# A change to a kernel

A Trainium2 kernel in raw Bass. Each change is traced through the code before it is run; then its result is given, and at the end why.

## The inputs

The reference program's inputs, by name, type and shape:

~~~text
L0_attn_a_x: float32 [2, 2048, 128]
L0_attn_a_Wq: float32 [128, 128]
L0_attn_a_bq: float32 [128]
L0_attn_a_Wk: float32 [128, 128]
L0_attn_a_bk: float32 [128]
L0_attn_a_Wv: float32 [128, 128]
L0_attn_a_bv: float32 [128]
L0_attn_a_Wo: float32 [128, 128]
L0_attn_a_bo: float32 [128]
L0_attn_b_W_up: float32 [128, 128]
L0_attn_b_W_v: float32 [128, 128]
L0_attn_b_W_proj: float32 [128, 128]
L0_attn_b_identity: float32 [128]
L0_attn_b_W_scan_raw: float32 [128, 128]
L0_ffn_Wg: float32 [128, 16]
L0_ffn_w1: float32 [16, 128, 512]
L0_ffn_w2: float32 [16, 512, 128]
~~~

## The kernel

This version passes the check below. Parts that the changes do not touch are left out, as marked.

~~~python
import concourse.bass as bass
from concourse import mybir
from contextlib import ExitStack
fp32 = mybir.dt.float32
bf16 = mybir.dt.bfloat16
i32 = mybir.dt.int32
ALU = mybir.AluOpType
ACT = mybir.ActivationFunctionType
AX = mybir.AxisListType
P = 128
B, T, D = 2, 2048, 128
N = B * T
H = 16
HD = D // H
NT = N // P
EPS = 1e-5
MASKED = -1e30
LEAST = -3e38
# ... lines 19 to 23 left out
ROW = D + 2 + D
# ... lines 25 to 27 left out
SC = 4
CW = N // SC // P
POLAR = [SPREAD] * 13 + [SETTLE] * 3
class Steps:
    def __init__(self, engine, semaphore, base=0):
        self.engine, self.semaphore, self.base, self.n = engine, semaphore, base, 0
    def then(self, instruction):
        self.n += 1
        instruction.then_inc(self.semaphore, 1)
        self.engine.wait_ge(self.semaphore, self.base + self.n)
# ... lines 38 to 45 left out
def finish_stats(nc, steps, st, tmp, mean, var):
# ... lines 47 to 54 left out
    return nc.vector.scalar_tensor_tensor(out=var, in0=dd, scalar=0.25, in1=m2, op0=ALU.mult, op1=ALU.add)
def project(nc, c, x, Wq, bq, Wk, bk, Wv, bv, Wo, bo, Wscan, q_parts, k_parts):
    CH = 512
    NCH = N // CH
    TC = CH // P
    NB = NT // B
    with ExitStack() as cx:
        def sb(name, shape, dt=fp32):
            return cx.enter_context(nc.sbuf_tensor(name, shape, dt))
        def ps(name, shape=(P, CH)):
            return cx.enter_context(nc.psum_tensor(name, list(shape), fp32))
        sem = stage_semaphores(nc, cx, "project_")
# ... lines 67 to 86 left out
        w_loaded, b_loaded, made = sem("w_loaded"), sem("b_loaded"), sem("made")
# ... lines 88 to 96 left out
        block = cx.enter_context(nc.Block())
        x_t = x.rearrange("(i p) d -> p i d", p=P)
        @block.sync
        def _(sp):
            for ch in range(NCH):
                sp.dma_start(c.X[:, ch * TC:(ch + 1) * TC, :], x_t[:, ch * TC:(ch + 1) * TC, :])\
# ... lines 103 to 108 left out
            sp.dma_start(bv_rows[:], bv.rearrange("(a d) -> a d", a=1).broadcast_to([P, D])).then_inc(b_loaded, 16)
            sp.dma_start(c.bo_rows[:], bo.rearrange("(a d) -> a d", a=1).broadcast_to([P, D])).then_inc(b_loaded, 16)
            for ch in range(NCH):
                k = ch % 4
                sp.wait_ge(lo_dve, ch + 1)
                sp.wait_ge(lo_pool, ch + 3)
                for a, dst in enumerate((q_parts, k_parts)):
                    sp.dma_start(dst.rearrange("a p t -> p a t")[:, :, ch * CH:(ch + 1) * CH], parts[k][:, a, :, :])\
                      .then_inc(stored[k], 16)
            for k in range(4):
# ... lines 119 to 147 stand in the diff
                pool.wait_ge(rstd_done, ch // (NCH // B) + 1)
                sl = (slice(None), bass.ds(ch * TC, TC))
                pool.wait_ge(xT_in_psum, ch + 1)
                nc.gpsimd.tensor_tensor(centred[u][:], c.X[sl], mean[sl].unsqueeze(2).broadcast_to([P, TC, D]),
                                        ALU.subtract).then_inc(centred_done, 1)
                pool.wait_ge(centred_done, ch + 1)
                nc.gpsimd.tensor_tensor(xn[u][:], centred[u][:], rstd[sl].unsqueeze(2).broadcast_to([P, TC, D]),
                                        ALU.mult).then_inc(xn_ready, 1)
            def last_part(ch, k):
                pool.wait_ge(mid_done, ch * 2 + 2)
                nc.gpsimd.tensor_tensor(parts[k][:, 1, 2, :], rest[k % 2][:, 1, :], parts[k][:, 1, 1, :], ALU.subtract)\
                  .then_inc(lo_pool, 1)
            normalise(0, 0)
            normalise(1, 1)
            for ch in range(NCH):
                if ch + 2 < NCH:
                    normalise(ch + 2, ch % 2)
                last_part(ch, ch % 4)
        @block.vector
        def _(dve):
            dve.sem_inc(v_done, 2)
            steps = Steps(dve, stat_steps)
            for b in range(B):
                half = slice(b * NB, (b + 1) * NB)
                dve.wait_ge(x_loaded[b], 16 * NCH // B)
                with dve.Fori(b * NB // 8, (b + 1) * NB // 8) as k:
                    for i in range(8):
                        nc.vector.bn_stats(st[:, bass.ds(k * 8 + i, 1), :], c.X[:, bass.ds(k * 8 + i, 1), :])\
# ... lines 176 to 179 left out
                nc.vector.reciprocal(rstd[:, half], std[:, half]).then_inc(rstd_done, 1)
# ... lines 181 to 185 left out
            with dve.Fori(0, NCH // 4) as it:
                for k in range(4):
                    ch, u = it * 4 + k, k % 2
                    dve.wait_ge(lo_pool, ch + 1)
                    for a in range(2):
                        dve.wait_ge(full_done, ch * 2 + a + 5)
                        nc.vector.tensor_tensor(rest[u][:, a, :], full[u][:, a, :], parts[k][:, a, 0, :], ALU.subtract)\
# ... lines 193 to 195 left out
                        if a == 0:
                            dve.wait_ge(mid_done, ch * 2 + 1)
                            nc.vector.tensor_tensor(parts[k][:, a, 2, :], rest[u][:, a, :], parts[k][:, a, 1, :],
                                                    ALU.subtract).then_inc(lo_dve, 1)
                    dve.wait_ge(v_in_psum, ch + 3)
                    nc.vector.tensor_tensor(c.V[:, :, bass.ds(ch, 1), :, :].rearrange("p h c i d -> p (c i) h d"),
                                            psV[u][:].rearrange("p (i h d) -> p i h d", i=TC, h=H),
                                            bv_rows[:].rearrange("p (h d) -> p h d", h=H).unsqueeze(1)
                                            .broadcast_to([P, TC, H, HD]), ALU.add).then_inc(v_done, 1)
            dve.wait_ge(norm_act, 2)
            nc.vector.reciprocal(norm[:, 2:3], norm[:, 1:2]).then_inc(norm_dve, 1)
            dve.wait_ge(norm_dve, 1)
            nc.vector.tensor_scalar(c.S[:, 0, :], c.S_nat[:], norm[:, 2:3], None, ALU.mult).then_inc(norm_dve, 1)
# ... lines 209 to 212 left out
        def _(act):
            act.sem_inc(xT_copied, 2)
            act.sem_inc(full_done, 4)
            act.sem_inc(rest_done, 4)
# ... lines 217 to 225 left out
            with act.Fori(0, NCH // 4) as it:
                for k in range(4):
# ... lines 228 to 230 left out
                    nc.scalar.activation(xnT[u][:], psT[u][:], ACT.Copy).then_inc(xT_copied, 1)
# ... lines 232 to 239 left out
        @block.tensor
        def _(pe):
            pe.sem_inc(xT_in_psum, 2)
            pe.sem_inc(v_in_psum, 2)
            pe.sem_inc(lo_pool, 2)
            for k in range(4):
                pe.sem_inc(stored[k], 32)
            pe.wait_ge(made, 7)
            pe.wait_ge(w_loaded, 80)
            for m in range(4):
                last = nc.tensor.transpose(psT[0][:, m * D:(m + 1) * D], W_nat[:, m, :], c.ident[:])
# ... lines 251 to 255 left out
            with pe.Fori(0, NCH // 4) as it:
                for k in range(4):
# ... lines 258 to 260 left out
                    for i in range(TC):
                        last = nc.tensor.transpose(psT[u][:, i * P:(i + 1) * P], xn[u][:, i, :], c.ident[:])
# ... lines 263 to 275 left out
            nc.tensor.transpose(psT[0][:, 0:D], c.S[:, 0, :], c.ident[:]).then_inc(norm_pe, 1)
def constants(nc, cx, c):
    def sb(name, shape, dt=fp32):
        return cx.enter_context(nc.sbuf_tensor(name, shape, dt))
    c.ident = sb("ident", [P, P])
    c.ident_b = sb("ident_b", [P, P], bf16)
    c.X = sb("X", [P, NT, D])
# ... lines 283 to 285 left out
    c.A_out = c.front[:].rearrange("p (i s d) -> p i s d", i=NT // B, s=B * H)
    c.v2 = c.front[:].rearrange("p (c j d) -> p c j d", c=SC, j=CW)
    c.weight = sb("weight", [P, NT, E_])
    c.token = sb("token", [P, NT])
    c.trash = sb("trash", [P, NT])
    c.up_to = sb("up_to", [P, P])
    c.ones = sb("ones", [P, P])
    c.restart = sb("restart", [P, E_, JQ])
    c.w1 = sb("w1", [P, KEPT, F])
# ... lines 295 to 301 stand in the diff
    c.blank = sb("blank", [P, ROW])
    c.S_nat = sb("S_nat", [P, D])
def attend(nc, c, q_parts, k_parts, max_dram, dispatched, w1):
    NH = B * H
    NQ = T // P
    G = 4
    QW = T // G
    SCALE = HD ** -0.5
    R = 3
    HALF = P // 2
    PROWS = 6 * HD
    ROWS = PROWS + 2
    UNROLL = 2 * R
    VW = HD + 1
    GP = G // 2
    DIAGONALS = ((4,), (2, 2), (1, 1, 2), (1, 1, 1, 1))
    STEPS, MAXES = [], []
    for g in range(G):
        kts, diagonal_kts = list(range(4 * g)), list(range(4 * g, 4 * g + 4))
        tiles = [(i, ck) for ck in range(g) for i in range(4 * g, 4 * g + 4)]
        diagonal_tiles = [(i, g) for i in range(4 * g + 3, 4 * g - 1, -1)]
        for count in DIAGONALS[g]:
            for own, below, order in ((kts, diagonal_kts, STEPS), (tiles, diagonal_tiles, MAXES)):
                batch = [own.pop(0) for _ in range(4 - count)] + [below.pop(0) for _ in range(count)]
                order += [(g, kt) for kt in batch] if order is STEPS else batch
    NS = len(STEPS)
    NBATCH = NS // 4
# ... lines 329 to 341 stand in the diff
        def ps(name, shape=(P, 512), dt=fp32):
            return cx.enter_context(nc.psum_tensor(name, list(shape), dt))
        sem = stage_semaphores(nc, cx, "attend_")
        Q = [sb(f"Qs{r}", [P, T], bf16) for r in range(R)]
        K = [sb(f"Ks{r}", [P, T], bf16) for r in range(R)]
        Vp = [sb(f"Vp{r}", [P, NQ, VW + 32]) for r in range(R)]
        probs = sb("probs", [P, 12, QW])
        probs0 = sb("probs0", [P, 4, QW])
        chunk_max = [sb(f"chunk_max{r}", [P, NQ, 4]) for r in range(R)]
        neg_max = [sb(f"neg_max{r}", [P, 2, NQ // 2]) for r in range(R)]
# ... lines 352 to 358 stand in the diff
        ps_o = ps("ps_o")
        ps_misc = ps("ps_misc")
        comb3 = ps_misc[:, 0:NQ * VW].rearrange("p (i w) -> p i w", w=VW)
        comb5 = ps_misc[:, 0:NQ * VW].rearrange("p (g o t w) -> p g o t w", g=GP, o=2, w=VW)
        rows_ps = ps_misc[0:NQ, 256:256 + P // 2].bitcast(bf16)
        stacks_loaded = [sem(f"stacks_loaded{r}") for r in range(R)]
        max_rows_loaded = [[sem(f"max_rows_loaded{r}{f}") for f in range(2)] for r in range(R)]
        max_rows_stored = [sem(f"max_rows_stored{f}") for f in range(2)]
# ... lines 367 to 376 stand in the diff
            section(-1, -1, 2, 1, False, True)
            section(0, 0, 0, 0, True, True)
            with engine.Fori(0, (NH - 2) // UNROLL) as it:
                for u in range(1, UNROLL + 1):
                    section(it * UNROLL + u, it * 2 + u // R, u % R, u % 2, True, True)
            section(NH - 1, (NH - 1) // R, (NH - 1) % R, (NH - 1) % 2, True, False)
        def rows_of(p, n):
            return slice(p * HALF, p * HALF + n)
        def following(j, r):
            return (j + 1, 0) if r == R - 1 else (j, r + 1)
        def preceding(j, r):
            return (j - 1, R - 1) if r == 0 else (j, r - 1)
        def wait(engine, semaphore, value):
            if not isinstance(value, int) or value > 0:
                engine.wait_ge(semaphore, value)
        def reads(s, name, nxt=True):
            if not isinstance(s, int) or s > 0:
                order = ["rows1", "comb", "rows0", "end"]
                if not nxt:
                    order.remove("rows0")
                return s * 3 + order.index(name)
            return ["rows0 of head 0", "rows1", "rows0", "end"].index(name) if s == 0 else 0
        @block.sync
        def _(sp):
            def load(s, j, r, p):
                rows, cols = bass.ds(s % H * HD, HD), bass.ds(s // H * T, T)
                for stack, parts, order in ((Q[r], q_parts, (0, 0, 0, 1, 1, 2)), (K[r], k_parts, (0, 1, 2, 0, 1, 0))):
                    for row, a in enumerate(order):
                        sp.dma_start(stack[p * HALF + row * HD:p * HALF + (row + 1) * HD, :], parts[a, rows, cols])\
                          .then_inc(stacks_loaded[r], 16)
            def place_max_rows(s, j, r, p, f):
                if f:
                    sp.wait_ge(misc_read, reads(s, "rows1") + 1)
                else:
                    sp.wait_ge(misc_read, reads(s - 1, "rows0") + 1)
# ... lines 412 to 414 left out
                sp.dma_start(Q[r][p * HALF + PROWS:p * HALF + ROWS, f * T // 2:(f + 1) * T // 2],
                             max_dram[f].rearrange("(a i) q -> a (i q)", a=2)).then_inc(max_rows_loaded[r][f], 16)
            BLANK = 2 * N // NH
            def blank_slots(s):
                sp.dma_start(dispatched[bass.ds(s * BLANK, BLANK), :].rearrange("(p j) w -> p j w", p=P),
                             c.blank[:].unsqueeze(1).broadcast_to([P, BLANK // P, ROW])).then_inc(blanked, 16)
            def section(s, j, r, p):
                place_max_rows(s, j, r, p, 1)
                if not isinstance(s, int) or s < NH - 2:
                    sp.wait_ge(scored, s * NS)
                    load(s + 2, *following(*following(j, r)), p)
                blank_slots(s)
                if not isinstance(s, int) or s < NH - 1:
# ... lines 428 to 430 left out
            sp.wait_ge(made, FILLED)
            for r in range(R):
                for p in range(2):
                    sp.dma_start(K[r][p * HALF + PROWS:p * HALF + ROWS, :], ones_row[:]).then_inc(ones_loaded, 16)
# ... lines 435 to 441 left out
            place_max_rows(1, 0, 1, 1, 0)
            with sp.Fori(0, (NH - 2) // UNROLL - 1) as it:
                for u in range(1, UNROLL + 1):
                    section(it * UNROLL + u, it * 2 + u // R, u % R, u % 2)
            for s in range(NH - 1 - UNROLL, NH):
                section(s, s // R, s % R, s % 2)
            sp.wait_ge(blanked, 16 * NH)
            sp.wait_ge(w1_loaded, 16 * KEPT // 2)
            sp.wait_ge(moe_made, 8)
# ... lines 451 to 457 stand in the diff
            for t in Vp:
                nc.gpsimd.memset(t[:, :, VW + HD:VW + HD + 1], 1.0).then_inc(made, 1)
            pool.wait_ge(made, n + R)
            assert (n, n + R) == (FILLED, MADE)
            nc.gpsimd.memset(c.blank[:], 0.0).then_inc(blank_made, 1)
            pool.wait_ge(blank_made, 1)
            nc.gpsimd.memset(c.blank[:, D:D + 1], float(N)).then_inc(blank_made, 1)
            nc.gpsimd.tensor_tensor(c.X[:], c.X[:], c.bo_rows[:].unsqueeze(1).broadcast_to([P, NT, D]), ALU.add)
            nc.gpsimd.memset(c.restart[:], 1.0).then_inc(moe_made, 1)
            nc.gpsimd.memset(c.up_to[:], 1.0).then_inc(moe_made, 1)
            nc.gpsimd.memset(c.ones[:], 1.0).then_inc(moe_made, 1)
            nc.gpsimd.iota(c.weight[:], pattern=[[0, NT], [-1, E_]], base=E_, channel_multiplier=0,
                           allow_small_or_imprecise_dtypes=True).then_inc(moe_made, 1)
            for t, base in ((c.token, 0), (c.trash, 2 * N)):
                nc.gpsimd.iota(t[:], pattern=[[P, NT]], base=base, channel_multiplier=1,
                               allow_small_or_imprecise_dtypes=True).then_inc(moe_made, 1)
            pool.wait_ge(moe_made, 6)
# ... lines 475 to 531 stand in the diff
                wait(act, max_rows_stored[f], s * 16)
                nc.scalar.activation(max_rows[f][:], rows_ps, ACT.Copy).then_inc(misc_read, 1)
            def copy_groups(s, gp):
                batches = s * NBATCH + (GROUP_END[2 * gp + 1] + 1)
# ... lines 536 to 541 stand in the diff
                    return
                first = isinstance(s, int) and s == 0
                for n in range(NBATCH):
                    wait(act, pv_done, s * NBATCH + (1 - NBATCH if n == 0 else n - 3 if n <= 3 else n - 2))
                    for q in range(4):
                        k = 4 * n + q
                        g, kt = STEPS[k]
                        q0 = max(0, kt - 4 * g) * P
# ... lines 550 to 555 stand in the diff
                        copy_rows(s, j, r, 1)
                        if not first:
                            copy_groups(s - 1, GP - 1)
                    if n == GROUP_END[1] + 1:
# ... lines 560 to 565 stand in the diff
            def score(s, j, r, p, k):
# ... lines 567 to 604 stand in the diff
                            pe.wait_ge(ones_loaded, 32 * R)
                        pe.wait_ge(max_rows_loaded[r][0], j * 16 + 16)
                    if k == 12:
                        pe.wait_ge(max_rows_loaded[r][1], j * 16 + 16)
                    wait(pe, exp_done, s * NS + (k - 2))
                if nxt:
                    if k == 0:
                        pe.wait_ge(stacks_loaded[r1], j1 * 192 + 192)
                    pe.wait_ge(max_reduced, (s + 1) * NS + (AHEAD + k - 2))
                if exp:
# ... lines 615 to 627 stand in the diff
                odd = g % 2 == 1
                first, last_batch = (any(STEPS[4 * n + q][1] == kt for q in range(4)) for kt in (0, 4 * g + 3))
                if first and not odd:
                    wait(pe, o_copied, s * GP + g // 2)
                cols = slice(0, 32) if odd else slice(VW, VW + 32)
                for q in range(4):
                    kt = STEPS[4 * n + q][1]
                    q0 = max(0, kt - 4 * g) * P if n else 0
                    src = probs[:, n % 3 * 4 + q, q0:] if n else probs0[:, q, :]
                    last = nc.tensor.matmul(ps_o[32 * q:32 * q + 32, q0:], Vp[r][:, kt, cols], src,
                                            start=first and not odd, stop=last_batch and odd)
                last.then_inc(pv_done, 1)
            def combine(s, gp, tiles):
                pe.wait_ge(o_copied, s * GP + (gp + 1))
                for t in tiles:
                    last = nc.tensor.matmul(comb5[:, gp, :, t, :], O_sb[gp][:, t * P:(t + 1) * P],
                                            c.select[:].rearrange("p (o w) -> p o w", o=2), start=True, stop=True)
# ... lines 645 to 651 stand in the diff
                first = isinstance(s, int) and s == 0
                j1, r1 = following(j, r)
                def misc(name):
                    wait(pe, misc_read, reads(s, name, nxt))
                if not exp:
                    if k == TURN_FIRST:
                        turn_rows(0, 0, 0)
                    return
                if k == TURN_SECOND:
                    misc("rows1")
                    turn_rows(s, r, 1)
                    if not first:
                        products(s - 1, (r - 1) % R, NBATCH - 1)
                elif k % 4 == MIDDLE:
                    products(s, r, k // 4 - 1)
                if k in COMBINE_LAST and not first:
                    misc("comb")
                    combine(s - 1, GP - 1, range(0, 2) if k == COMBINE_LAST[0] else range(2, 4))
                if k == TURN_FIRST and nxt:
                    misc("rows0")
                    turn_rows(s + 1, r1, 0)
                if k in COMBINE_FIRST:
                    misc("end")
                    combine(s, 0, range(0, 2) if k == COMBINE_FIRST[0] else range(2, 4))
            def section(s, j, r, p, exp, nxt):
                for k in range(NS):
                    scores(s, j, r, p, k, exp, nxt)
                    between(s, j, r, k, exp, nxt)
            sections(pe, section)
            products(NH - 1, (NH - 1) % R, NBATCH - 1)
            pe.wait_ge(misc_read, reads(NH - 1, "end", False))
            combine(NH - 1, GP - 1, range(4))
def moe(nc, c, name, source, Wg, w1, w2, dispatched, first_row, routed, polar_steps):
    J = NT
    TC = 4
    NCH = J // TC
    CQ = NCH // QUARTERS
    S2 = CAP // P
    FT = F // P
    with ExitStack() as cx:
        def sb(n, shape, dt=fp32):
            return cx.enter_context(nc.sbuf_tensor(f"{name}_{n}", shape, dt))
        def ps(n, shape):
            return cx.enter_context(nc.psum_tensor(f"{name}_{n}", shape, fp32))
        sem = stage_semaphores(nc, cx, f"{name}_")
# ... lines 697 to 702 left out
        rows = sb("rows", [P, J, ROW])
        x = rows[:, :, D + 2:]
# ... lines 705 to 730 left out
        wg_loaded, made, filled = sem("wg_loaded"), sem("made"), sem("filled")
# ... lines 732 to 737 left out
        chosen, exp_done, counts_in_psum, counted = (sem(n) for n in ("chosen", "exp_done", "counts_in_psum", "counted"))
# ... lines 739 to 746 left out
        block = cx.enter_context(nc.Block())
        def wait(engine, semaphore, value):
            if value > 0:
                engine.wait_ge(semaphore, value)
# ... lines 751 to 778 left out
        def _(pool):
            nc.gpsimd.memset(onehot[:, 0, :], 0.0).then_inc(made, 1)
            nc.gpsimd.tensor_copy(rows[:, :, D], c.token[:]).then_inc(made, 1)
            for step in polar_ident:
                nc.gpsimd.tensor_scalar(polar_ident[step][:], c.ident[:], step[0], None, ALU.mult).then_inc(polar_made, 1)
            pool.wait_ge(made, 2)
            for q in range(QUARTERS):
# ... lines 786 to 788 left out
                for j in range(q * JQ, (q + 1) * JQ):
                    pool.indirect_dma_start(dispatched, bass.IndirectOffsetOnAxis(ap=slot_i[:, j:j + 1], axis=0),
                                            rows[:, j, :], None).then_inc(scattered, 16)
# ... lines 792 to 803 left out
        def _(dve):
            steps = Steps(dve, steps_done)
            def statistics(q):
                for ch in chunks_of(q):
                    tiles = slice(ch * TC, (ch + 1) * TC)
                    dve.wait_ge(a_out_in_psum, ch + 1)
                    nc.vector.tensor_tensor(x[:, tiles, :], psY[ch % 2][:].rearrange("p (i d) -> p i d", d=D),
                                            c.X[:, tiles, :], ALU.add).then_inc(x_ready, 1)
# ... lines 812 to 819 left out
            def normalise(q):
                dve.wait_ge(rstd_ready, q + 1)
                for j in range(q * JQ, (q + 1) * JQ):
                    nc.vector.tensor_scalar(rows[:, j, 0:D], x[:, j, :], mean[:, j:j + 1], rstd[:, j:j + 1],
                                            ALU.subtract, ALU.mult).then_inc(xs_ready, 1)
# ... lines 825 to 837 left out
            def assign(q):
# ... lines 839 to 862 left out
                dve.wait_ge(exp_done, q + 1)
                steps.then(nc.vector.tensor_reduce(total, work[:, tiles], axis=AX.X, op=ALU.add))
                nc.vector.reciprocal(rows[:, tiles, D + 1], total).then_inc(slots_ready, 1)
# ... lines 866 to 878 left out
            def polar(i):
# ... lines 880 to 884 left out
                nc.vector.scalar_tensor_tensor(out=Z_pol, in0=A_pol, scalar=b, in1=polar_ident[polar_steps[i]][:],
                                               op0=ALU.mult, op1=ALU.add).then_inc(Z_done, 1)
                dve.wait_ge(AA_in_psum, i + 1)
                dve.wait_ge(Z_done, i + 1)
                nc.vector.scalar_tensor_tensor(out=Y_pol, in0=polar_ps[i % 2][:, 0:D], scalar=a2, in1=Z_pol,
                                               op0=ALU.mult, op1=ALU.add).then_inc(Y_done, 1)
# ... lines 891 to 909 left out
        def _(act):
            def copy_source(ch):
# ... lines 912 to 914 left out
                nc.scalar.activation(aT[ch % 2][:], psT[ch % 2], ACT.Copy).then_inc(aT_copied, 1)
            def copy_tokens(ch):
# ... lines 917 to 919 left out
                nc.scalar.activation(xsT[ch % 2][:], psT[ch % 2], ACT.Copy).then_inc(xsT_copied, 1)
# ... lines 921 to 926 left out
            def copy_totals(q):
                act.wait_ge(counts_in_psum, 2 * (q + 1))
                nc.scalar.activation(totals[q][:].rearrange("p e j -> p j e"),
                                     psD[0][:, q * JQ * E_:(q + 1) * JQ * E_].rearrange("p (j e) -> p j e", e=E_),
                                     ACT.Copy).then_inc(counted, 1)
                nc.scalar.activation(work[:, quarter(q)], expd[:, quarter(q)], ACT.Exp).then_inc(exp_done, 1)
# ... lines 933 to 945 left out
            def copy_rows(e):
# ... lines 947 to 949 left out
                nc.scalar.activation(dT[e % 2], psD[e % 2][:, 0:CAP], ACT.Copy).then_inc(d_copied, 1)
            copy_rows(0)
            copy_rows(1)
            for e in range(E_):
                if e and e + 1 < E_:
                    copy_rows(e + 1)
                if e < len(polar_steps):
                    act.wait_ge(A_in_psum, e + 1)
                    nc.scalar.activation(A_pol, polar_ps[e % 2][:, 0:D], ACT.Copy).then_inc(A_copied, 1)
# ... lines 959 to 969 left out
        def _(pe):
# ... lines 971 to 996 left out
            def gate(ch):
                pe.wait_ge(xsT_copied, ch + 1)
                q, first = ch // CQ, ch % CQ * TC
# ... lines 1000 to 1013 left out
            pe.wait_ge(made, 1)
# ... lines 1015 to 1078 left out
SHIFTS = [1 << k for k in range(T.bit_length() - 1)]
RMS_EPS = 1e-8
SHIFT_MOVES = 4
def scan_tensors(nc, cx, c):
    def sb(name, shape, dt=fp32):
        return cx.enter_context(nc.sbuf_tensor(name, shape, dt))
# ... lines 1085 to 1090 left out
    sem = stage_semaphores(nc, cx, "scan_tensors_")
# ... lines 1092 to 1094 left out
def shift_in(sp, c, ch, shift):
    left, own = c.L[ch], c.q[:, ch]
    first = ch % (SC // B) == 0
    before = None if first else c.q[:, ch - 1]
# ... lines 1099 to 1107 left out
        for rows in (slice(0, P // 2), slice(P // 2, P)):
# ... lines 1109 to 1117 left out
def scan_inputs(nc, c, routed, W_up, W_v, W_proj, identity):
    with ExitStack() as cx:
        def sb(name, shape, dt=fp32):
            return cx.enter_context(nc.sbuf_tensor(name, shape, dt))
        def ps(name):
            return cx.enter_context(nc.psum_tensor(name, [P, CW * P], fp32))
        sem = stage_semaphores(nc, cx, "scan_inputs_")
# ... lines 1125 to 1138 left out
        block = cx.enter_context(nc.Block())
# ... lines 1140 to 1152 left out
        def _(dve):
# ... lines 1154 to 1166 left out
            nc.vector.reciprocal(rstd[:], std[:]).then_inc(rstd_done, 1)
            dve.wait_ge(rstd_done, 1)
            def normalise(ch):
                if ch >= 2:
                    dve.wait_ge(xT_in_psum, ch - 1)
                for j in range(CW):
                    i = ch * CW + j
                    last = nc.vector.tensor_scalar(c.U[ch % 2][:, j, :], c.X2[:, ch, j, :], mean[:, i:i + 1],
                                                   rstd[:, i:i + 1], ALU.subtract, ALU.mult)
                last.then_inc(xn_ready, 1)
# ... lines 1177 to 1185 left out
        def _(act):
            act.wait_ge(stat_steps, 4)
            nc.scalar.activation(std[:], var[:], ACT.Sqrt).then_inc(std_done, 1)
            def copy_tokens(ch):
# ... lines 1190 to 1192 left out
                nc.scalar.activation(c.UT[ch % 2][:], psT[ch % 2][:], ACT.Copy).then_inc(xT_copied, 1)
            copy_tokens(0)
            for ch in range(SC):
# ... lines 1196 to 1198 left out
                nc.scalar.activation(c.q[:, ch].rearrange("p j d -> p (j d)"), psQ[:], ACT.Copy).then_inc(q_copied, 1)
        @block.tensor
        def _(pe):
# ... lines 1202 to 1214 left out
            for ch in range(SC):
# ... lines 1216 to 1218 left out
                for m, (dst, read, ready) in enumerate(((psQ, q_copied, q_in_psum), (psV, v_copied, v_in_psum))):
                    if ch >= 1:
                        pe.wait_ge(read, ch)
# ... lines 1222 to 1225 left out
def scan(nc, c):
    LA, LW, CE = LANES, W_LANE, CW * D
    NS = len(SHIFTS)
    G = NS * SC
    ROWS = CW * LA
# ... lines 1231 to 1233 left out
    with ExitStack() as cx:
        def sb(name, shape, dt=fp32):
            return cx.enter_context(nc.sbuf_tensor(name, shape, dt))
        def ps(name, width):
            return cx.enter_context(nc.psum_tensor(name, [P, width], fp32))
        sem = stage_semaphores(nc, cx, "scan_")
# ... lines 1240 to 1252 left out
        scores = psS[:, P:2 * P].rearrange("p (r m) -> p r m", m=LA)
        p_done, part_done, x_new, gated = sem("p_done"), sem("part_done"), sem("x_new"), sem("gated")
        sT_in_psum, sT_copied, s_in_psum = (sem(n) for n in ("sT_in_psum", "sT_copied", "s_in_psum"))
        best_done, shifted_done, exp_done, total_done, weighed = (
            sem(n) for n in ("best_done", "shifted_done", "exp_done", "total_done", "weighed"))
# ... lines 1258 to 1261 left out
        block = cx.enter_context(nc.Block())
# ... lines 1263 to 1270 left out
        def wait(engine, semaphore, value):
            if not isinstance(value, int) or value > 0:
                engine.wait_ge(semaphore, value)
# ... lines 1274 to 1287 left out
        def _(pool):
# ... lines 1289 to 1296 left out
            for ch in range(SC):
                pool.wait_ge(x_new, G - SC + ch + 1)
                nc.gpsimd.tensor_tensor(c.v2[:, ch], c.v2[:, ch], c.q[:, ch], ALU.mult).then_inc(gated, 1)
            pool.wait_ge(gated, SC)
        @block.vector
        def _(dve):
            def section(g, s, ch, head):
                u, v = ch % 2, 1 - ch % 2
                if reached(g, 1):
                    dve.wait_ge(p_done, g)
                    nc.vector.tensor_reduce(part_scores[:], lane_products[v][:, :, :, 0:PART].rearrange("p l r d -> p (l r) d"),
                                            axis=AX.X, op=ALU.add).then_inc(part_done, 1)
                if reached(g, 3):
                    dve.wait_ge(rs_done, g - 2)
                    nc.vector.tensor_tensor(psZ[:].rearrange("p (r d) -> p r d", d=LW),
                                            psZ[:].rearrange("p (r d) -> p r d", d=LW),
                                            rs[:].rearrange("p j l -> p (j l)").unsqueeze(2)
                                            .broadcast_to([P, ROWS, LW]), ALU.mult).then_inc(z_done, 1)
# ... lines 1315 to 1318 left out
                if reached(g, 1):
                    dve.wait_ge(s_in_psum, g)
                    nc.vector.tensor_reduce(best[:], scores, axis=AX.X, op=ALU.max).then_inc(best_done, 1)
                    dve.wait_ge(best_done, g)
                    nc.vector.tensor_tensor(shifted[:], scores, best[:].unsqueeze(2).broadcast_to([P, LA * CW, LA]),
                                            ALU.subtract).then_inc(shifted_done, 1)
                    dve.wait_ge(exp_done, g)
# ... lines 1326 to 1329 left out
                    for half in range(2):
                        rows = slice(half * ROWS // 2, (half + 1) * ROWS // 2)
                        dve.wait_ge(v_in_psum, (g - 1) * 2 + (half + 1))
                        nc.vector.tensor_tensor(weighted[v][:, rows],
# ... lines 1334 to 1337 left out
                                                .broadcast_to([P, ROWS // 2, LA, LW]), ALU.mult).then_inc(weighed, 1)
# ... lines 1339 to 1347 left out
        def _(act):
            act.preload_act_table_set("natural_log_exp_and_others")
            def section(g, s, ch, head):
                u, v = ch % 2, 1 - ch % 2
                def copy_z(half):
                    cols = slice(half * CE // 2, (half + 1) * CE // 2)
                    act.wait_ge(zT_in_psum, (g - 2) * 2 + (half + 1))
                    nc.scalar.activation(zT[:, cols], psZT[:, cols], ACT.Copy).then_inc(zT_copied, 1)
                def copy_u(half):
                    cols = slice(half * CE // 2, (half + 1) * CE // 2)
                    act.wait_ge(u_in_psum, g * 2 + (half + 1))
                    nc.scalar.activation(c.UT[u][:, cols], psU[:], ACT.Copy).then_inc(uT_copied, 1)
                if reached(g, 1):
                    act.wait_ge(sT_in_psum, g)
                    nc.scalar.activation(scores_T[:], psS[:, 0:P], ACT.Copy).then_inc(sT_copied, 1)
                    act.wait_ge(shifted_done, g)
                    wait(act, weighed, g * 2 - 2)
                    nc.scalar.activation(expd[:].rearrange("p l r -> p (l r)"), shifted[:].rearrange("p r m -> p (r m)"),
                                         ACT.Exp, scale=LW ** -0.5).then_inc(exp_done, 1)
# ... lines 1367 to 1395 left out
        def _(pe):
            def section(g, s, ch, head):
# ... lines 1398 to 1407 left out
                def turn_scores():
                    pe.wait_ge(sT_copied, g)
                    wait(pe, shifted_done, g - 1)
                    nc.tensor.transpose(psS[:, P:2 * P], scores_T[:], c.ident[:]).then_inc(s_in_psum, 1)
# ... lines 1412 to 1503 left out
~~~

## The check

Each version is built for the chip and then run in the instruction-level simulator with its race detector on. The run must end, and the outputs must be finite and agree with the reference within bounds. A version can fail by a data race, a semaphore race, a deadlock, NaN or inf, wrong values, a read of memory that it has not written, or a refusal by the build. The simulator fills memory that was never written with NaN and refuses most reads of bytes that still belong to an earlier tile. The race detector takes semaphore waits and drains, with what follows from them, as order. Queue order serves between TensorE's matmuls and transposes, except in the row-tile case below; on another engine it does not order a compute instruction's write after an earlier compute instruction's read, whatever the distance. It also counts as data races, when nothing orders them, two engines on one PSUM bank and 32-partition quadrant, reads included; two matmuls from different row tiles of one tiling mode into one bank and quadrant; and two Pool instructions in which different Q7 cores both read or both write the same 16 partitions, the cores being counted from each operand's start partition. A wait on an engine's compute instruction covers its earlier compute instructions. Most reads of SBUF or PSUM bytes last written under another tensor's name are refused, padding included.

## Change 1, to the kernel above

~~~diff
--- before.py
+++ after.py
@@ -119,29 +119,17 @@
                 sp.wait_ge(stored[k], 32 + 32 * (NCH // 4))
         @block.gpsimd
         def _(pool):
-            for t, value in ((c.ident, 0.0), (c.ident_b, 0.0), (c.causal, 0.0), (c.select, 0.0),
+            for t, value in ((c.ident, 0.0), (c.ident_b, 0.0), (c.later, 0.0), (c.select, 0.0),
                              (ones, 1.0)):
                 nc.gpsimd.memset(t[:], value).then_inc(made, 1)
             pool.wait_ge(made, 5)
             for m in (c.ident, c.ident_b):
                 nc.gpsimd.affine_select(out=m[:], in_=m[:], compare_op=ALU.not_equal, fill=1.0, base=0,
                                         pattern=[[-1, P]], channel_multiplier=1).then_inc(made, 1)
-            def hide(rows, kind, half, base):
-                step = 1 if kind else -1
-                nc.gpsimd.affine_select(out=c.causal[rows, kind, half, :], in_=c.causal[rows, kind, half, :],
-                                        compare_op=ALU.is_ge, fill=MASKED, base=step * -base, pattern=[[step, P]],
-                                        channel_multiplier=-step).then_inc(made, 1)
-            for kind in range(2):
-                for half in range(2):
-                    hide(slice(0, P), kind, half, (half - 1) * P // 2)
-            pool.wait_ge(made, 11)
-            nc.gpsimd.memset(c.causal[0:P // 2], 0.0).then_inc(made, 1)
-            pool.wait_ge(made, 12)
-            for kind in range(2):
-                for half in range(2):
-                    hide(slice(0, P // 2), kind, half, half * P // 2)
+            nc.gpsimd.affine_select(out=c.later[:, -P:], in_=c.later[:, -P:], compare_op=ALU.is_ge, fill=MASKED, base=0,
+                                    pattern=[[-1, P]], channel_multiplier=1).then_inc(made, 1)
             for g in range(4):
-                pool.wait_ge(made, 16 + g)
+                pool.wait_ge(made, 8 + g)
                 nc.gpsimd.affine_select(out=c.select[:], in_=c.select[:], compare_op=ALU.not_equal, fill=1.0,
                                         base=-32 * g, pattern=[[-1, 2 * (HD + 1)]], channel_multiplier=1).then_inc(made, 1)
             def normalise(ch, u):
@@ -295,7 +283,7 @@
 def attention_tensors(nc, cx, c):
     def sb(name, shape, dt=fp32):
         return cx.enter_context(nc.sbuf_tensor(name, shape, dt))
-    c.causal = sb("causal", [P, 2, 2, P], bf16)
+    c.later = sb("later", [P, T // 4])
     c.select = sb("select", [P, 2 * (HD + 1)])
     c.V = sb("V", [P, H, 8, 4, HD])
     c.bo_rows = sb("bo_rows", [P, D])
@@ -329,13 +317,16 @@
     MIDDLE = 2
     GROUP_END = {g: sum(4 * f + 4 for f in range(g + 1)) // 4 - 1 for g in range(G)}
     AHEAD = 16 * NS
-    FILLED, MADE = 2 * R + 2, 3 * R + 2
+    FILLED, MADE = 2 * R + 3, 3 * R + 3
     FIRST_MAXES = 12
+    TAKE, INVERT = 18, 22
     TURN_SECOND, TURN_FIRST = 2, 20
     COMBINE_LAST, COMBINE_FIRST = (11, 16), (28, 32)
     assert len(set(MAXES)) == NS and all(i < NQ // 2 for i, ck in MAXES[:FIRST_MAXES])
     assert all((kt >= 4 * g) == (ck == i // 4) and (kt < 4 * g or kt - 4 * g == 3 - i % 4)
                for (g, kt), (i, ck) in zip(STEPS, MAXES))
+    DIAGONAL = [kt >= 4 * g for g, kt in STEPS]
+    MASKS = [sum(DIAGONAL[:4 * n + 4]) for n in range(NBATCH)]
     with ExitStack() as cx:
         def sb(name, shape, dt=fp32):
             return cx.enter_context(nc.sbuf_tensor(name, shape, dt))
@@ -352,7 +343,9 @@
         neg_max_b = [sb(f"neg_max_b{r}", [P, 2, 2, NQ // 2], bf16) for r in range(R)]
         max_rows = [sb(f"max_rows{f}", [NQ, P], bf16) for f in range(2)]
         O_sb = [sb(f"O_sb{u}", [P, QW]) for u in range(2)]
-        inv = sb("inv", [P, NQ])
+        raw = [sb(f"raw{u}", [P, NQ, VW]) for u in range(2)]
+        inv = [sb(f"inv{u}", [P, NQ]) for u in range(2)]
+        no_max = sb("no_max", [P, NQ // 2])
         ones_row = sb("ones_row", [2, T], bf16)
         ps_max = [ps(f"ps_max{u}") for u in range(R)]
         ps_s = [ps(f"ps_s{u}") for u in range(R)]
@@ -367,10 +360,11 @@
         ones_loaded, made, v_staged = sem("ones_loaded"), sem("made"), sem("v_staged")
         blank_made, blanked, moe_made, w1_loaded = (sem(n) for n in ("blank_made", "blanked", "moe_made", "w1_loaded"))
         max_scored, max_reduced = sem("max_scored"), sem("max_reduced")
-        neg_max_steps = sem("neg_max_steps")
+        masked, masks_due, diagonal_due = sem("masked"), sem("masks_due"), sem("diagonal_due")
+        neg_max_done, neg_max_split = sem("neg_max_done"), sem("neg_max_split")
         rows_in_psum = sem("rows_in_psum")
         scored, exp_done, pv_done, o_copied = sem("scored"), sem("exp_done"), sem("pv_done"), sem("o_copied")
-        combined, inv_done = sem("combined"), sem("inv_done")
+        combined, inv_done, normalised = (sem(n) for n in ("combined", "inv_done", "normalised"))
         misc_read = sem("misc_read")
         block = cx.enter_context(nc.Block())
         def sections(engine, section):
@@ -451,7 +445,7 @@
         @block.gpsimd
         def _(pool):
             n = 0
-            for t, value in [(t, 0.0) for t in Vp] + [(t, LEAST) for t in chunk_max] + [(probs0, 0.0), (ones_row, 1.0)]:
+            for t, value in [(t, 0.0) for t in Vp] + [(t, LEAST) for t in chunk_max] + [(probs0, 0.0), (ones_row, 1.0), (no_max, 0.0)]:
                 nc.gpsimd.memset(t[:], value).then_inc(made, 1)
                 n += 1
             pool.wait_ge(made, n)
@@ -475,57 +469,92 @@
             nc.gpsimd.memset(c.restart[:, :, 0:1], 0.0).then_inc(moe_made, 1)
             nc.gpsimd.affine_select(out=c.up_to[:], in_=c.up_to[:], compare_op=ALU.is_ge, fill=0.0, base=0,
                                     pattern=[[1, P]], channel_multiplier=-1).then_inc(moe_made, 1)
+            def split_maxima(s, r, f):
+                half = neg_max_b[r][:, f]
+                pool.wait_ge(neg_max_done, s * 2 + (f + 1))
+                nc.gpsimd.tensor_tensor(half[:, 0, :], neg_max[r][:, f, :], no_max[:], ALU.add).then_inc(neg_max_split, 1)
+                pool.wait_ge(neg_max_split, s * 4 + (2 * f + 1))
+                nc.gpsimd.tensor_tensor(half[:, 1, :], neg_max[r][:, f, :], half[:, 0, :], ALU.subtract)\
+                  .then_inc(neg_max_split, 1)
+            def normalise(s, p):
+                pool.wait_ge(inv_done, s)
+                nc.gpsimd.tensor_tensor(c.A_out[:, :, bass.ds(s - 1, 1), :].rearrange("p i s d -> p i (s d)"),
+                                        raw[p][:, :, 0:HD], inv[p][:].unsqueeze(2).broadcast_to([P, NQ, HD]), ALU.mult)\
+                  .then_inc(normalised, 1)
+            def mask(s, batches):
+                for n in batches:
+                    for q in range(4):
+                        k = 4 * n + q
+                        if DIAGONAL[k]:
+                            g, kt = STEPS[k]
+                            block = (probs[:, n % 3 * 4 + q] if n else probs0[:, q])[:, (kt - 4 * g) * P:(kt - 4 * g + 1) * P]
+                            pool.wait_ge(exp_done, s * NS + (k + 1))
+                            pool.sem_inc(masks_due, 1)
+                            nc.gpsimd.affine_select(out=block, in_=block, compare_op=ALU.is_ge, fill=0.0, base=0,
+                                                    pattern=[[1, P]], channel_multiplier=-1).then_inc(masked, 1)
             def section(s, j, r, p, exp, nxt):
                 if nxt:
                     h, b = (s + 1) % H, (s + 1) // H
                     wait(pool, pv_done, (s - 1) * NBATCH + 1)
                     nc.gpsimd.tensor_copy(Vp[(r + 1) % R][:, :, VW:VW + HD], c.V[:, bass.ds(h, 1), bass.ds(b * 4, 4), :, :]
                                           .rearrange("p h c i d -> p (h c i) d")).then_inc(v_staged, 1)
+                if exp:
+                    mask(s, range(0, 3))
+                if nxt:
+                    split_maxima(s + 1, (r + 1) % R, 0)
+                if exp:
+                    mask(s, range(3, 6))
+                if exp and not (isinstance(s, int) and s == 0):
+                    normalise(s, p)
+                if exp:
+                    mask(s, range(6, NBATCH))
+                if nxt:
+                    split_maxima(s + 1, (r + 1) % R, 1)
             sections(pool, section)
+            normalise(NH, NH % 2)
+            pool.wait_ge(normalised, NH + 2)
         @block.vector
         def _(dve):
             dve.sem_inc(max_reduced, AHEAD)
             dve.wait_ge(made, MADE)
             def negate_maxima(s, r, f):
-                half = neg_max_b[r][:, f]
                 nc.vector.tensor_reduce(neg_max[r][:, f, :], chunk_max[r][:, f * NQ // 2:(f + 1) * NQ // 2, :],
-                                        axis=AX.X, op=ALU.max, negate=True).then_inc(neg_max_steps, 1)
-                dve.wait_ge(neg_max_steps, s * 6 + (3 * f + 1))
-                nc.vector.tensor_copy(half[:, 0, :], neg_max[r][:, f, :]).then_inc(neg_max_steps, 1)
-                dve.wait_ge(neg_max_steps, s * 6 + (3 * f + 2))
-                nc.vector.tensor_tensor(half[:, 1, :], neg_max[r][:, f, :], half[:, 0, :], ALU.subtract)\
-                  .then_inc(neg_max_steps, 1)
-            def normalise(s):
-                dve.wait_ge(combined, s * GP)
-                nc.vector.reciprocal(inv[:], comb3[:, :, HD]).then_inc(inv_done, 1)
-                dve.wait_ge(inv_done, s)
-                nc.vector.tensor_tensor(c.A_out[:, :, bass.ds(s - 1, 1), :].rearrange("p i s d -> p i (s d)"),
-                                        comb3[:, :, 0:HD], inv[:].unsqueeze(2).broadcast_to([P, NQ, HD]), ALU.mult)\
-                  .then_inc(misc_read, 1)
+                                        axis=AX.X, op=ALU.max, negate=True).then_inc(neg_max_done, 1)
+            def invert(p, read):
+                dve.wait_ge(misc_read, read + 1)
+                nc.vector.reciprocal(inv[p][:], raw[p][:, :, HD]).then_inc(inv_done, 1)
             def section(s, j, r, p, exp, nxt):
                 first = isinstance(s, int) and s <= 0
                 r1 = (r + 1) % R
                 for k, (i, ck) in enumerate(MAXES if nxt else []):
-                    dve.wait_ge(max_scored, (s + 1) * NS + (k + 1))
                     scores, out = ps_max[(k + r1) % R], chunk_max[r1][:, i, ck:ck + 1]
                     w = QW if ck < i // 4 else (i % 4 + 1) * P
-                    nc.vector.tensor_reduce(out, scores[:, 0:w], axis=AX.X, op=ALU.max).then_inc(max_reduced, 1)
+                    if DIAGONAL[k]:
+                        if k == 0 or DIAGONAL[k - 1]:
+                            dve.wait_ge(max_scored, (s + 1) * NS + (k + 1))
+                            dve.sem_inc(diagonal_due, 1)
+                        nc.vector.tensor_tensor_reduce(scores[:, 0:w], scores[:, 0:w], c.later[:, QW - w:], 1.0,
+                                                       LEAST, ALU.add, ALU.max, out).then_inc(max_reduced, 1)
+                    else:
+                        dve.wait_ge(max_scored, (s + 1) * NS + (k + 2 if k + 1 < NS and DIAGONAL[k + 1] else k + 1))
+                        nc.vector.tensor_reduce(out, scores[:, 0:w], axis=AX.X, op=ALU.max).then_inc(max_reduced, 1)
                     if k == FIRST_MAXES - 1:
                         dve.wait_ge(max_reduced, (s + 1) * NS + (AHEAD + k + 1))
                         negate_maxima(s + 1, r1, 0)
-                    if k == COMBINE_LAST[1] + 1 and exp and not first:
-                        normalise(s)
+                    if k == INVERT and exp and not first:
+                        invert(p, reads(s, "comb"))
                 if nxt:
                     dve.wait_ge(max_reduced, (s + 1) * NS + (AHEAD + NS))
                     negate_maxima(s + 1, r1, 1)
                 else:
-                    normalise(s)
+                    invert(p, reads(s, "comb", False))
             sections(dve, section)
-            normalise(NH)
-            dve.wait_ge(misc_read, reads(NH - 1, "end", False) + 1)
+            invert(NH % 2, reads(NH - 1, "end", False))
+            dve.wait_ge(inv_done, NH)
         @block.scalar
         def _(act):
             act.preload_act_table_set("natural_log_exp_and_others")
+            act.sem_inc(normalised, 2)
             act.wait_ge(made, FILLED)
             def copy_rows(s, j, r, f):
                 act.wait_ge(rows_in_psum, s * 2 + (f + 1))
@@ -536,6 +565,10 @@
                 act.wait_ge(pv_done, batches)
                 wait(act, combined, s * GP + (gp - 1))
                 nc.scalar.activation(O_sb[gp][:], ps_o[:], ACT.Copy).then_inc(o_copied, 1)
+            def take_combined(s, p):
+                act.wait_ge(combined, s * GP)
+                act.wait_ge(normalised, s)
+                nc.scalar.activation(raw[p][:], comb3, ACT.Copy).then_inc(misc_read, 1)
             def section(s, j, r, p, exp, nxt):
                 if not exp:
                     copy_rows(0, 0, 0, 0)
@@ -550,6 +583,8 @@
                         dst = (probs0[:, q, q0:] if n == 0 else probs[:, n % 3 * 4 + q, q0:])
                         act.wait_ge(scored, s * NS + (k + 1))
                         nc.scalar.activation(dst, ps_s[(k + r) % R][:, q0:], ACT.Exp, scale=SCALE).then_inc(exp_done, 1)
+                        if k == TAKE and not first:
+                            take_combined(s, p)
                         if k == TURN_FIRST + 1 and nxt:
                             copy_rows(s + 1, *following(j, r), 0)
                     if n == 0:
@@ -560,6 +595,7 @@
                         copy_groups(s, 0)
             sections(act, section)
             copy_groups(NH - 1, GP - 1)
+            take_combined(NH, NH % 2)
         @block.tensor
         def _(pe):
             pe.wait_ge(made, MADE)
@@ -567,38 +603,16 @@
                 g, kt = STEPS[k]
                 q0 = max(0, kt - 4 * g) * P
                 rows = rows_of(p, ROWS)
-                diagonal = kt >= 4 * g
-                last = nc.tensor.matmul(ps_s[(k + r) % R][:, q0:], K[r][rows, kt * P:(kt + 1) * P],
-                                        Q[r][rows, g * QW + q0:(g + 1) * QW], start=True, stop=not diagonal)
-                if not diagonal:
-                    last.then_inc(scored, 1)
+                nc.tensor.matmul(ps_s[(k + r) % R][:, q0:], K[r][rows, kt * P:(kt + 1) * P],
+                                 Q[r][rows, g * QW + q0:(g + 1) * QW], start=True, stop=True).then_inc(scored, 1)
             def score_for_max(s, j, r, p, k):
                 i, ck = MAXES[k]
                 w = QW if ck < i // 4 else (i % 4 + 1) * P
                 rows = rows_of(p, PROWS)
-                diagonal = ck == i // 4
-                last = nc.tensor.matmul(ps_max[(k + r) % R][:, 0:w], Q[r][rows, i * P:(i + 1) * P],
-                                        K[r][rows, ck * QW:ck * QW + w], start=True, stop=not diagonal)
-                if not diagonal:
-                    last.then_inc(max_scored, 1)
-            def mask_scores(r, p, k, half):
-                g, kt = STEPS[k]
-                q0 = (kt - 4 * g) * P + half * HALF
-                rows = rows_of(p, HALF)
-                last = nc.tensor.matmul(ps_s[(k + r) % R][:, q0:q0 + HALF], c.causal[rows, 0, half, :], c.ident_b[rows, rows],
-                                        start=False, stop=half == 1)
-                if half:
-                    last.then_inc(scored, 1)
-            def mask_for_max(r, p, k, half):
-                k0 = MAXES[k][0] % 4 * P + half * HALF
-                rows = rows_of(p, HALF)
-                last = nc.tensor.matmul(ps_max[(k + r) % R][:, k0:k0 + HALF], c.causal[rows, 1, half, :],
-                                        c.ident_b[rows, rows], start=False, stop=half == 1)
-                if half:
-                    last.then_inc(max_scored, 1)
+                nc.tensor.matmul(ps_max[(k + r) % R][:, 0:w], Q[r][rows, i * P:(i + 1) * P],
+                                 K[r][rows, ck * QW:ck * QW + w], start=True, stop=True).then_inc(max_scored, 1)
             def scores(s, j, r, p, k, exp, nxt):
                 j1, r1 = following(j, r)
-                diagonal = STEPS[k][1] >= 4 * STEPS[k][0]
                 if exp:
                     if k == 0:
                         if isinstance(s, int) and s == 0:
@@ -615,13 +629,9 @@
                     score(s, j, r, p, k)
                 if nxt:
                     score_for_max(s + 1, j1, r1, 1 - p, k)
-                for half in range(2 if diagonal else 0):
-                    if exp:
-                        mask_scores(r, p, k, half)
-                    if nxt:
-                        mask_for_max(r1, 1 - p, k, half)
             def products(s, r, n):
                 pe.wait_ge(exp_done, s * NS + 4 * (n + 1))
+                pe.wait_ge(masked, s * MASKS[-1] + MASKS[n])
                 if n == 0:
                     pe.wait_ge(v_staged, s + 1)
                 g = STEPS[4 * n][0]
@@ -645,7 +655,7 @@
                 if t == 3:
                     last.then_inc(combined, 1)
             def turn_rows(s, r, f):
-                pe.wait_ge(neg_max_steps, s * 6 + 3 * (f + 1))
+                pe.wait_ge(neg_max_split, s * 4 + 2 * (f + 1))
                 nc.tensor.transpose(rows_ps, neg_max_b[r][:, f].rearrange("p a i -> p (a i)"), c.ident_b[:])\
                   .then_inc(rows_in_psum, 1)
             def between(s, j, r, k, exp, nxt):
~~~

### Trace

1. Hunks in order.
 - Constants in project: `c.causal` and its `hide` fills go. `c.later` [128,512] fp32 gets a memset and one affine_select. `made` thresholds for `select` become 8+g.
 - Tensors: `causal` is replaced by `later`.
 - Attend constants: FILLED=9, MADE=12, TAKE=18, INVERT=22, DIAGONAL, MASKS.
 - Buffers: `raw[2]`, `inv[2]`, `no_max`.
 - Semaphores: `masked`, `masks_due`, `diagonal_due`, `neg_max_done`, `neg_max_split`, `normalised`.
 - Pool gains split_maxima, normalise and mask. DVE gains tensor_tensor_reduce in place in `ps_max`, and `invert`. ACT gains take_combined. PE loses the mask matmuls and gains a wait on `masked`.

2. `made` in project. Five memsets give 5, the two ident selects 7, the `later` select 8. `select` waits 8, 9, 10, 11 for g=0..3, so each sees its predecessor complete. PE's `wait_ge(made, 7)` follows both ident selects. The `later` select reads after `made` 5. The counts agree.

3. `made` in attend. The list has 3 Vp, 3 chunk_max, probs0, ones_row and no_max, which is 9 = 2R+3. With three Vp column memsets it is 12 = MADE. The assert holds. ACT waits 9, DVE and PE 12. Pool reads `no_max` after its own wait for n+R.

4. Mask geometry. `later[:, -P:]` keeps 0 where partition − column ≥ 0, query ≥ key, else −1e30. `c.later[:, QW - w:]` has width w, so its last 128 columns lie on the diagonal block that ends the row tile of width (i%4+1)*128. For probs, partition is key and column is query, and pattern [1], multiplier −1 keeps query ≥ key. The block starts at (kt−4g)*128, equal to the q0 of exp and, for n > 0, of products. For n=0 the rest of `probs0` is the memset zero. Values match causal attention. Future scores now pass through exp before zeroing; they differ from the maximum by ordinary dot products of 8 elements, so overflow is not indicated by the lines.

5. Operands. tensor_tensor_reduce takes one PSUM input and one SBUF input and writes fp32 PSUM, legal for VectorE, where the Trainium skill's PSUM page limits an instruction to one PSUM tensor input. Pool's new instructions in attend touch `raw`, `inv`, `no_max`, `neg_max`, `neg_max_b`, probs and A_out, all SBUF, all from partition 0, so cores stay on their own partitions. Whether the builder accepts the slice `-P:` and the positional arguments is not stated.

6. Can DVE read `ps_max` too early where its wait is skipped? For diagonal k with a non-diagonal k−1, the wait of k−1 was (s+1)*NS + (k−1)+2 = k+1, which covers score k. For k=0..3 all are diagonal, and each waits k+1. Could the early wait deadlock? DVE at index k waits for score k+1; PE issues it once max_reduced has count k−1, indices through k−2. DVE has finished those. No cycle appears.

7. PE rewriting `ps_max`: before k it waits AHEAD + (s+1)*NS + k−2, so index k−3, the former holder of the bank, is reduced and its in-place write is over. A start=True matmul then overwrites.

8. Probs. ACT exp raises `exp_done`; Pool waits s*NS+k+1, then selects in place. PE waits `masked` s*16+MASKS[n]. MASKS ends at 16 because each g has four diagonal tiles. ACT reuses a slot through pv_done: for n=4 the count s*10+2 covers batch 1, for n=1 s*10−2 covers the previous head's batch 7, for n=3 batch 9. pv_done follows the PE wait on `masked`, so it also orders Pool's write. `masks_due` and `diagonal_due` have no waiter, so they gate nothing.

9. Pool's order as a deadlock question, middle section s=5. The Vp copy waits pv_done 41, head 4 batch 0, long past. Masks of batches 0–2 wait exps through 12. split_maxima(6,·,0) waits neg_max_done 13, raised after DVE index 11. Masks 3–5 come next; products(3) at PE k=18 needs batch 3, reachable since DVE index 11 needs at most PE index 12. normalise(5) waits inv_done 5, DVE after index 22, which needs at most max score index 23. ACT's take after exp 18 needs PE's combine at k=16. Batch 6 is needed at PE k=30, later than all these. Last, split f=1 needs all 40 maxima; PE asks for it at k=2 of the next section. No cycle.

10. `misc_read`. Head 0: rows0 gives 1; section 0 gives rows1 2, rows0 3. Section 1: rows1 4, take 5, rows0 6. invert waits reads(1,"comb")+1 = 5, the take. PE's rows0 wait at k=20 is 5 and ACT takes after exp 18, before its exp 19; PE at k=20 needs only exp_done through index 17, so it can arrive and wait. Section 31 (nxt False): rows1 94, take 95, final 96; invert waits 95 and 96. All increments now come from ACT alone.

11. `normalised` starts with ACT's +2. take(s) waits s: for s=1, 2 already met; for s=3, normalise(1) is needed, the last reader of raw[1]. Final take(32) needs 30 normalises, and raw[0] was last read by the 30th. Could Pool's increment precede ACT's +2? Pool's first follows inv_done, misc_read and ACT's take, all behind the sem_inc. Pool ends at 34 = NH+2. invert writing inv[p] follows take(s), hence normalise(s−2), so that reuse is ordered too.

12. Removed waits: `neg_max_steps` became done/split. Split counts: s*4+1, +2, +3, +4; turn_rows waits s*4+2 or +4. neg_max[r] is rewritten three heads later, behind max_scored from PE, which already waited on the split of the old head. neg_max_b is reread by transpose before that same PE progress. Pool's second split waits for its first. chunk_max: negate waits max_reduced 12 and 40 within the head; its next write three heads on follows that chain.

13. First and last sections: s=−1 has no mask or take and does split for head 0; s=0 skips normalise, take and invert on all three engines. s=31: DVE does only invert, Pool masks and normalises 31, then normalise(32) waits inv_done 32. inv calls total 31+1. ps_misc: ACT reads comb3 after combined 2s, and PE does not write the bank until rows0 at misc_read s*3+2, after the take. No PE/ACT overlap.

14. Space: +1024 for later over causal, +1152 raw, +64 inv, +32 no_max, about 2.2 KiB; the total cannot be formed from the printed lines.

15. Weighing: no fault was found. The riskiest access is Pool's in-place select on probs, closed by `pe.wait_ge(masked, s * MASKS[-1] + MASKS[n])`; next is the skipped DVE wait, closed by the k+2 wait. Residual doubt lies in builder acceptance of the new calls and in unseen space. The forecast is a pass.

Verdict before the run: it passes the check (chance of passing: 84 in 100).

### Result

The version passed the check. It also gave the right result on a Trainium2 chip.

## Why change 1 passed

A near version failed with a data race:

~~~text
RaceCondition: Single-core race (core 0)
WRITE(masked_scores) without proper synchronization with prior op WRITE(masked_scores) which is DVE instruction #102, but this WRITE is only synchronized with DVE instructions through #101.
Prior Instruction I-2437 : DVE TENSOR_TENSOR_REDUCE_ADD_MAX out=[dt.float32@masked_scores_set:[[512, 128], [1, 512]], dt.float32@chunk_max0_set+12:[[64, 128], [1, 1]]] in=[dt.float32@ps_max0_set:[[512, 128], [1, 512]], dt.float32@later_set:[[512, 128], [1, 512]], -300000000000000000000000000000000000000, 1] isa_opcode=174 verify=True op_name=TENSOR_TENSOR_REDUCE_ADD_MAX rd1_en=True subdim=0 shape=CustomDveShape.TTSS imm2=0.0 row=1 perf_max=0 stateful=False 
[cut]
~~~

From that version to this one:

~~~diff
--- before.py
+++ after.py
@@ -347,5 +347,4 @@
         inv = [sb(f"inv{u}", [P, NQ]) for u in range(2)]
         no_max = sb("no_max", [P, NQ // 2])
-        masked_scores = sb("masked_scores", [P, QW])
         ones_row = sb("ones_row", [2, T], bf16)
         ps_max = [ps(f"ps_max{u}") for u in range(R)]
@@ -535,5 +534,5 @@
                             dve.wait_ge(max_scored, (s + 1) * NS + (k + 1))
                             dve.sem_inc(diagonal_due, 1)
-                        nc.vector.tensor_tensor_reduce(masked_scores[:, 0:w], scores[:, 0:w], c.later[:, QW - w:], 1.0,
+                        nc.vector.tensor_tensor_reduce(scores[:, 0:w], scores[:, 0:w], c.later[:, QW - w:], 1.0,
                                                        LEAST, ALU.add, ALU.max, out).then_inc(max_reduced, 1)
                     else:
~~~

The easiest place to break is the output of `tensor_tensor_reduce`, a full tile that DVE writes for each diagonal score. It now lands in `scores`, which is `ps_max[(k + r1) % R]`, so three banks take turns.

Before PE refills a bank for index k it runs `pe.wait_ge(max_reduced, (s + 1) * NS + (AHEAD + k - 2))`, which covers the reduce of index k−3, that bank's last user. DVE then waits on `max_scored` for k. Each DVE write is thus ordered after the previous DVE write to its bank. NS = 40 leaves 1 modulo 3 and r advances by 1, so the rotation holds across heads.

The near version wrote every diagonal result into one `masked_scores`. There the same waits order only index k−3, while the previous write may be index k−1. The message says so: the new write is ordered through #101, not #102. The prior instruction writes `chunk_max0_set+12` from `ps_max0_set` at width 512. Read as elements, that is i=3, ck=0, so k=0 of a head with r1=0. The unnamed second write is likely k=1.

The deciding rule comes from the message: DVE queue order does not order two DVE writes. The check's text says outright only that queue order does not put a write after an earlier read there, and it names semaphore waits and drains as what does count as order.

The trace in hindsight. The forecast was right. Steps 6 and 7 decided it: the skipped DVE wait is covered by count k+1, and PE refills a bank only after index k−3, whose "in-place write is over". Together they give the DVE-to-DVE order that the near version lacked, though neither names that hazard, and step 15 ranks Pool's select on probs above it.

Recounting gives 9 and 12 for `made`, 40 scores and 16 masks per head, `misc_read` 95 and 96 at the end, 30 normalises before the last take, and 2272 bytes of growth.

The pass settles step 5's doubt about builder acceptance of `-P:` and the positional arguments, and step 14's doubt about space. It also settles, for the inputs run, step 4's guess that unmasked scores do not overflow.

To carry over. When a DVE instruction gains a full-tile output, follow the semaphore chain from each write of that buffer to the next one. Waits that cover only index k−3 suit three rotating banks, not one shared scratch tile.
